# A change to a kernel

A Trainium2 kernel in raw Bass. Each change is traced through the code before it is run; then its result is given, and at the end why.

## The inputs

From the reference program:

~~~python
kernel_name = 'mk_adj_preln_d2_adj_r2_13f6dd'
~~~

The reference program's inputs, by name, type and shape:

~~~text
x: float32 [2048, 512]
adj: float32 [2048, 2048]
L0_gnn_adj_scaling_factor: float32 []
L0_gnn_weight: float32 [512, 512]
L0_gnn_wgt_alpha: float32 []
L0_gnn_act_alpha: float32 []
L0_gnn_act_alpha2: float32 []
~~~

## The kernel

This version passes the check below.

~~~python
import numpy as np
import concourse.bass as bass
from concourse import mybir
from contextlib import ExitStack
P = 128
N = 2048
D = 512
T = N // P
KD = D // P
W = N // 2
B = W // P
UNITS = 2 * T
PAIR = 2 * N
RING = 4
AHEAD = 12
ACT_LEVELS = 2 ** 4 - 1
WGT_LEVELS = 2 ** 3 - 1
SA = 256.0
SG = 256.0
SZ = 32.0
GROUPS = (0, 2, 4, 8, 12, T)
LATE_GROUPS = (0, 13, T)
LATE_SUMS = (0, 1, 2, 3)
MAGIC = 1.5 * 2.0 ** 23
EPS = 1e-5
def gnn_kernel(nc, x, adj, adj_scale, weight, wgt_alpha, act_alpha, act_alpha2, out):
    f32, f16 = mybir.dt.float32, mybir.dt.float16
    ALU, ACT, AXIS = mybir.AluOpType, mybir.ActivationFunctionType, mybir.AxisListType
    ds = bass.ds
    ctx = ExitStack()
    with ctx:
        def sb(name, cols, dt=f32):
            return ctx.enter_context(nc.sbuf_tensor(name, [P, cols], dt))
        def pb(name, cols, dt=f32):
            return ctx.enter_context(nc.psum_tensor(name, [P, cols], dt))
        def sem(name):
            return ctx.enter_context(nc.semaphore(name))
        at = sb("at", T * PAIR, f16)
        feat = sb("feat", T * D)
        featp = feat[:, :].bitcast(f16)
        small = sb("small", T * D, f16)
        a_in = sb("a_in", 4 * W)
        zp = a_in[:, :].bitcast(f16)
        split = sb("split", 2 * 2 * W, f16)
        splitf = split[:, :].bitcast(f32)
        tmp = sb("tmp", 2 * D)
        ident = sb("ident", P, f16)
        ident32 = sb("ident32", P)
        mean_of = sb("mean_of", P)
        scal = sb("scal", 4)
        rec = sb("rec", 4)
        cst = sb("cst", 8)
        c_act, c_sup, c_out, c_wgt = cst[:, 0:1], cst[:, 1:2], cst[:, 2:3], cst[:, 3:4]
        b_wgt = cst[:, 4:5]
        st = sb("st", 8 * 6)
        mv = sb("mv", T * 2)
        mv3 = mv[:, :].rearrange("p (t two) -> p t two", two=2)
        pause = sb("pause", 1)
        var = sb("var", 2 * T)
        inv = sb("inv", 2 * T)
        nt1 = sb("nt1", 2 * T)
        nt2 = sb("nt2", 2 * T)
        rowsum = sb("rowsum", UNITS)
        mask = sb("mask", T)
        rd = sb("rd", T)
        shift = sb("shift", T)
        cz = sb("cz", T)
        wstat = sb("wstat", 4)
        colp = sb("colp", UNITS * B)
        late_shift = sb("late_shift", T)
        cols = sb("cols", T)
        def late(tile, off, cols, dt):
            v = at[:, tile * PAIR + off:tile * PAIR + off + cols * (2 if dt == f32 else 1)]
            return v.bitcast(f32) if dt == f32 else v
        w_raw = late(14, 0, KD * D, f32)
        w_int = late(13, 0, KD * D, f16)
        hq = [late(13, 2048 + 1024 * k, 2 * D, f16) for k in range(2)]
        xq = [late(12, 2048 * k, 2 * D, f32) for k in range(2)]
        sq = [late(11, 2048 * k, 2 * D, f32) for k in range(2)]
        hT = [late(10, 1024 * k, 2 * D, f16) for k in range(2)]
        ps_a = pb("ps_a", 2 * D)
        ps_b = pb("ps_b", 2 * D)
        ps_p = pb("ps_p", 2 * D)
        ps_h = pb("ps_h", D)
        ps_m = pb("ps_m", D)
        BANK = [ps_a[:, 0:D], ps_a[:, D:2 * D], ps_b[:, 0:D], ps_b[:, D:2 * D], ps_h[:, :], ps_m[:, :],
                ps_p[:, 0:D], ps_p[:, D:2 * D]]
        def turn_bank(u):
            return ps_p if u < 2 else ps_b if u % 2 == 0 else ps_a
        def turn_before(u):
            return 0 if u in (0, 2) else u - 1 if u > 3 else 1 if u == 1 else 0
        hT_ps_bank = [ps_h[:, :].bitcast(f16), ps_m[:, :].bitcast(f16)]
        def sup_banks(m):
            return ps_b if m % 2 == 0 else ps_a
        def l0_bank(r):
            if r >= 14:
                return (ps_h, ps_m)[r - 14][:, :]
            return ps_p[:, (r % 2) * D:(r % 2 + 1) * D]
        scal_in = sem("scal_in")
        w_in = [sem("w_in0"), sem("w_in1")]
        x_in = [sem(f"x_in{n}") for n in range(T // 2)]
        a_arr = [sem(f"a_arr{k}") for k in range(AHEAD)]
        s_pre = [sem(f"s_pre{k}") for k in range(2)]
        s_arr = [sem(f"s_arr{k}") for k in range(4)]
        x1_stored = [sem(f"x1_stored{t}") for t in range(T)]
        x1_back = [sem(f"x1_back{k}") for k in range(4)]
        out_stored = sem("out_stored")
        consts = sem("consts")
        chain = sem("chain")
        var_ready = sem("var_ready")
        sd_ready = sem("sd_ready")
        wst_ready = sem("wst_ready")
        wst_ps = sem("wst_ps")
        w_scaled = sem("w_scaled")
        w_ready = sem("w_ready")
        c_wgt_ready = sem("c_wgt_ready")
        shift_ready = sem("shift_ready")
        xn_ready = sem("xn_ready")
        hq_ready = sem("hq_ready")
        hT_ps = sem("hT_ps")
        hT_ready = sem("hT_ready")
        sup_ps = sem("sup_ps")
        sup_out = sem("sup_out")
        sup_rounded = sem("sup_rounded")
        sq_ready = sem("sq_ready")
        turned = sem("turned")
        rs_done = sem("rs_done")
        athi = sem("athi")
        atlo = sem("atlo")
        prod_done = sem("prod_done")
        x1_ready = sem("x1_ready")
        gt_ready = sem("gt_ready")
        ghi = sem("ghi")
        late_ready = sem("late_ready")
        g_ready = sem("g_ready")
        sum_ready = sem("sum_ready")
        shi = sem("shi")
        slo = sem("slo")
        half_used = sem("half_used")
        z_ps = sem("z_ps")
        zhi = sem("zhi")
        z_ready = sem("z_ready")
        y_done = sem("y_done")
        y_out = sem("y_out")
        block = ctx.enter_context(nc.Block())
        x_tiles = x.rearrange("(t p) d -> p t d", p=P)
        out_tiles = out.rearrange("(t p) d -> p t d", p=P)
        feat3 = feat[:, :].rearrange("p (t d) -> p t d", d=D)
        at4 = at[:, :].rearrange("p (r two i) -> p r two i", two=2, i=N)
        def unit_in(u):
            if RING <= u < AHEAD:
                return late((9, 8, 7, 15)[(u - RING) // 2], u % 2 * 2 * W, W, f32)
            return a_in[:, (u % RING) * W:(u % RING + 1) * W]
        def before(u):
            return u - AHEAD if u < AHEAD + RING else u - RING
        def sum_in(v):
            if v == 0:
                return splitf[:, W:2 * W]
            if v == 1:
                return tmp[:, :]
            k = (v - 2) % 4
            return a_in[:, k * W:(k + 1) * W]
        def sum_arrival(v):
            return s_pre[v] if v < 2 else s_arr[(v - 2) % 4]
        def sum_arrivals(v):
            return 16 if v < 2 else 16 * ((v - 2) // 4 + 1)
        def used(v):
            return v - v // T + 1
        def part(k, lo):
            return split[:, (2 * k + lo) * W:(2 * k + lo + 1) * W]
        def at_half(r, lo, h):
            return at[:, r * PAIR + lo * N + h * W:r * PAIR + lo * N + (h + 1) * W]
        def at_block(r, lo, j):
            return at[:, ds(r * PAIR + lo * N + j * P, P)]
        def at_across(h, lo, j):
            return at4[:, B * h:B * (h + 1), lo, j * P:(j + 1) * P]
        def g_part(t, lo):
            return featp[:, ds(t * 2 * D + lo * D, D)]
        def z_part(j, lo):
            if j < B:
                return small[:, (2 * j + lo) * D:(2 * j + lo + 1) * D]
            return zp[:, (2 * (j - B) + lo) * D:(2 * (j - B) + lo + 1) * D]
        def arr_sem(u):
            return a_arr[u] if u < AHEAD else a_arr[u % RING]
        TURNS = {r: [2 * r + 4, 2 * r + 5] for r in range(4, T - 2)}
        TURNS.update({1: [4, 5, 6], 2: [7, 8], 3: [9, 10, 11]})
        def arrivals(u):
            return 16 if u < AHEAD else 16 * ((u - AHEAD) // RING + 2)
        @block.sync
        def _(sp):
            def load_x(n):
                sp.dma_start(feat3[:, 2 * n:2 * n + 2, :], x_tiles[:, 2 * n:2 * n + 2, :]).then_inc(x_in[n], 16)
            def rows(u):
                sp.dma_start(unit_in(u), adj[(u // 2) * P:(u // 2 + 1) * P, (u % 2) * W:(u % 2 + 1) * W])\
                  .then_inc(arr_sem(u), 16)
            def rows_again(u):
                sp.wait_ge(turned, before(u) + 1)
                sp.wait_ge(rs_done, before(u) + 1)
                rows(u)
            def store_x1(t):
                sp.wait_ge(x1_ready, t + 1)
                sp.dma_start(out_tiles[:, t:t + 1, :], feat3[:, t:t + 1, :]).then_inc(x1_stored[t], 16)
            def sums(v):
                h, j = v // T, v % T
                sp.dma_start(sum_in(v), adj[j * P:(j + 1) * P, h * W:(h + 1) * W]).then_inc(sum_arrival(v), 16)
            for h in range(2):
                sp.dma_start(w_raw[:, 2 * h * D:2 * (h + 1) * D].rearrange("p (k d) -> p k d", d=D),
                             weight.rearrange("(k p) d -> p k d", p=P)[:, 2 * h:2 * h + 2, :]).then_inc(w_in[h], 16)
            for n in range(4):
                load_x(n)
            rows(0)
            rows(1)
            for n in range(4, T // 2):
                load_x(n)
            for u in range(2, AHEAD):
                rows(u)
            sums(0)
            sums(1)
            for u in range(AHEAD, UNITS):
                rows_again(u)
                if u % 2 and u >= 13:
                    store_x1((u - 13) // 2)
            store_x1(10)
            for v in range(2, 6):
                sp.wait_ge(turned, UNITS - 6 + v + 1)
                sp.wait_ge(rs_done, UNITS - 6 + v + 1)
                sums(v)
            store_x1(11)
            store_x1(12)
            for v in range(6, UNITS):
                if v in (6, 7, 8):
                    store_x1(v + 7)
                sp.wait_ge(slo, v - 3)
                sums(v)
            sp.wait_ge(z_ps, 2 * B)
            for k in range(4):
                for t in range(4 * k, 4 * k + 4):
                    sp.wait_ge(x1_stored[t], 16)
                sp.dma_start(feat3[:, 4 * k:4 * k + 4, :], out_tiles[:, 4 * k:4 * k + 4, :]).then_inc(x1_back[k], 16)
            for t in range(T):
                sp.wait_ge(y_out, t + 1)
                sp.dma_start(out_tiles[:, t:t + 1, :], feat3[:, t:t + 1, :]).then_inc(out_stored, 16)
            sp.wait_ge(out_stored, 16 * T)
        @block.gpsimd
        def _(pool):
            nc.gpsimd.memset(mean_of[:, :], 1.0 / P).then_inc(consts, 1)
            nc.gpsimd.memset(ident32[:, :], 0.0).then_inc(consts, 1)
            pool.wait_ge(consts, 2)
            nc.gpsimd.affine_select(out=ident32[:, :], in_=ident32[:, :], compare_op=ALU.not_equal, fill=1.0,
                                    base=0, pattern=[[-1, P]], channel_multiplier=1).then_inc(consts, 1)
            pool.wait_ge(consts, 3)
            nc.gpsimd.tensor_copy(ident[:, :], ident32[:, :]).then_inc(consts, 1)
        @block.scalar
        def _(act):
            for n, v in ((2, act_alpha), (1, wgt_alpha), (3, act_alpha2), (0, adj_scale)):
                act.dma_start(scal[:, n:n + 1], v.partition_broadcast(P)).then_inc(scal_in, 16)
            def root(n, a, b):
                act.wait_ge(var_ready, n)
                nc.scalar.activation(nt1[:, a:b], var[:, a:b], ACT.Sqrt).then_inc(sd_ready, 1)
            def group_root(g):
                root(g + 1, GROUPS[g] + (g > 0), GROUPS[g + 1] + 1)
            def late_sqrt(g):
                root(6 + g, 0 if g == 0 else T + LATE_GROUPS[g], T + LATE_GROUPS[g + 1])
            def row_sum(u):
                act.wait_ge(arr_sem(u), arrivals(u))
                act.wait_ge(turned, u + 1)
                nc.scalar.activation(unit_in(u), unit_in(u), ACT.Copy, accum_out=rowsum[:, u:u + 1]).then_inc(rs_done, 1)
            def hi_turned(u):
                act.wait_ge(turned, u + 1)
                nc.scalar.activation(at_half(u // 2, 0, u % 2), turn_bank(u)[:, :], ACT.Copy, scale=SA)\
                  .then_inc(athi, 1)
            def normalise(n):
                if 2 * n in GROUPS:
                    act.wait_ge(shift_ready, GROUPS.index(2 * n) + 1)
                if n >= 2:
                    act.wait_ge(hq_ready, n - 1)
                for t in (2 * n, 2 * n + 1):
                    last = nc.scalar.activation(xq[n % 2][:, (t % 2) * D:(t % 2 + 1) * D], feat[:, t * D:(t + 1) * D],
                                                ACT.Relu, bias=shift[:, t:t + 1], scale=rd[:, t:t + 1])
                last.then_inc(xn_ready, 1)
            def copy_transposes(m):
                act.wait_ge(hT_ps, m + 1)
                if m >= 2:
                    act.wait_ge(sup_ps, m - 1)
                nc.scalar.activation(hT[m % 2], hT_ps_bank[m % 2], ACT.Relu, scale=-1.0).then_inc(hT_ready, 1)
            def scale_support(m):
                act.wait_ge(sup_ps, m + 1)
                if m >= 2:
                    act.wait_ge(sup_rounded, m - 1)
                nc.scalar.activation(sq[m % 2], sup_banks(m)[:, :], ACT.Relu, scale=c_sup).then_inc(sup_out, 1)
            def scale_weights(h):
                act.wait_ge(c_wgt_ready, 1)
                half = w_raw[:, 2 * h * D:2 * (h + 1) * D]
                nc.scalar.activation(half, half, ACT.Identity, bias=b_wgt, scale=c_wgt).then_inc(w_scaled, 1)
            def g_tile(t):
                act.wait_ge(late_ready, 1 + (t >= LATE_GROUPS[1]))
                if t >= 2:
                    act.wait_ge(g_ready, t - 1)
                else:
                    act.wait_ge(slo, 2)
                nc.scalar.activation(tmp[:, (t % 2) * D:(t % 2 + 1) * D], feat[:, t * D:(t + 1) * D], ACT.Relu,
                                     bias=late_shift[:, t:t + 1], scale=rd[:, t:t + 1]).then_inc(gt_ready, 1)
            def g_hi(t):
                act.wait_ge(x1_stored[t], 16)
                act.wait_ge(gt_ready, t + 1)
                nc.scalar.activation(g_part(t, 0), tmp[:, (t % 2) * D:(t % 2 + 1) * D], ACT.Copy).then_inc(ghi, 1)
            def sum_hi(v):
                act.wait_ge(sum_ready, v + 1)
                if v >= 2 and (v - 2) % T == T - 1:
                    act.wait_ge(z_ps, B * ((v - 2) // T + 1))
                elif v >= 2:
                    act.wait_ge(half_used, used(v - 2))
                nc.scalar.activation(part(v % 2, 0), sum_in(v), ACT.Copy).then_inc(shi, 1)
            def z_hi(t):
                act.wait_ge(z_ps, t + 1)
                nc.scalar.activation(z_part(t, 0), BANK[t % B], ACT.Copy, scale=cz[:, t:t + 1]).then_inc(zhi, 1)
            group_root(0)
            normalise(0)
            scale_weights(0)
            group_root(1)
            scale_weights(1)
            normalise(1)
            copy_transposes(0)
            group_root(2)
            copy_transposes(1)
            normalise(2)
            scale_support(0)
            hi_turned(0)
            normalise(3)
            copy_transposes(2)
            group_root(3)
            scale_support(1)
            hi_turned(1)
            copy_transposes(3)
            for n in range(4, T // 2):
                if n == 5:
                    group_root(4)
                normalise(n)
                scale_support(n - 2)
                copy_transposes(n)
            scale_support(T // 2 - 2)
            scale_support(T // 2 - 1)
            hi_turned(2)
            hi_turned(3)
            for u in range(4, UNITS):
                hi_turned(u)
                if u < 8:
                    row_sum(2 * u - 8)
                    row_sum(2 * u - 7)
                else:
                    row_sum(u)
                if u == 22:
                    sum_hi(0)
                if u == 26:
                    sum_hi(1)
            late_sqrt(0)
            g_tile(0)
            g_hi(0)
            g_tile(1)
            g_hi(1)
            late_sqrt(1)
            for v in range(2, T):
                g_tile(v)
                sum_hi(v)
                g_hi(v)
            sum_hi(T)
            for t in range(B - 1):
                z_hi(t)
            sum_hi(T + 1)
            z_hi(B - 1)
            for v in range(T + 2, UNITS):
                sum_hi(v)
            for t in range(B, T):
                z_hi(t)
        @block.vector
        def _(dve):
            count = [0]
            def link(ins, fill=None):
                ins.then_inc(chain, 1)
                count[0] += 1
                if fill:
                    fill()
                dve.wait_ge(chain, count[0])
            def rsqrt(n, s, fill=()):
                fill = list(fill) + [None] * (4 - len(fill))
                dve.wait_ge(sd_ready, n)
                link(nc.vector.reciprocal(s(inv), s(nt1)), fill[0])
                link(nc.vector.tensor_tensor(s(nt2), s(inv), s(inv), ALU.mult), fill[1])
                link(nc.vector.tensor_tensor(s(nt2), s(nt2), s(var), ALU.mult), fill[2])
                link(nc.vector.tensor_scalar(s(nt2), s(nt2), -0.5, 1.5, ALU.mult, ALU.add), fill[3])
            def stats(t):
                return st[:, 24 + 6 * (t % 4):30 + 6 * (t % 4)]
            def bn(t):
                if t % 2 == 0:
                    dve.wait_ge(x_in[t // 2], 16)
                return nc.vector.bn_stats(stats(t), feat[:, t * D:(t + 1) * D])
            def aggr(n, fill=None):
                for t in (2 * n, 2 * n + 1):
                    last = nc.vector.bn_aggr(mv[:, 2 * t:2 * t + 2], stats(t))
                link(last, fill)
            def group_var(a, b):
                nc.vector.tensor_scalar(var[:, a + 1:b + 1], mv3[:, a:b, 1], EPS, None, ALU.add).then_inc(var_ready, 1)
            def group_scale(n, fill=()):
                a, b = GROUPS[n], GROUPS[n + 1]
                skip = 1 if a else 0
                fill = list(fill) + [None] * (6 - len(fill))
                rsqrt(n + 1, lambda t: t[:, a + skip:b + 1], fill[:4])
                link(nc.vector.scalar_tensor_tensor(rd[:, a:b], inv[:, a + 1:b + 1], c_act, nt2[:, a + 1:b + 1],
                                                    ALU.mult, ALU.mult), fill[4])
                link(nc.vector.scalar_tensor_tensor(shift[:, a:b], mv3[:, a:b, 0], -1.0, rd[:, a:b],
                                                    ALU.mult, ALU.mult), fill[5])
                nc.vector.tensor_scalar(shift[:, a:b], shift[:, a:b], float(ACT_LEVELS), None, ALU.add)\
                  .then_inc(shift_ready, 1)
            def quantise(n):
                dve.wait_ge(xn_ready, n + 1)
                if n >= 2:
                    dve.wait_ge(hT_ps, n - 1)
                nc.vector.tensor_scalar(hq[n % 2], xq[n % 2], -(MAGIC + ACT_LEVELS), MAGIC, ALU.add, ALU.add)\
                  .then_inc(hq_ready, 1)
            def round_support(m):
                dve.wait_ge(sup_out, m + 1)
                nc.vector.tensor_scalar(small[:, 2 * m * D:2 * (m + 1) * D], sq[m % 2], MAGIC, -MAGIC,
                                        ALU.add, ALU.add).then_inc(sup_rounded, 1)
            def clip_support(m):
                dve.wait_ge(sup_rounded, m + 1)
                both = small[:, 2 * m * D:2 * (m + 1) * D]
                nc.vector.tensor_scalar(both, both, float(ACT_LEVELS), None, ALU.min).then_inc(sq_ready, 1)
            def round_weights(h):
                dve.wait_ge(w_scaled, h + 1)
                return nc.vector.tensor_scalar(w_int[:, 2 * h * D:2 * (h + 1) * D], w_raw[:, 2 * h * D:2 * (h + 1) * D],
                                               MAGIC, -MAGIC, ALU.add, ALU.add)
            def weights_out(h):
                half = w_int[:, 2 * h * D:2 * (h + 1) * D]
                nc.vector.tensor_scalar(half, half, float(WGT_LEVELS), float(-WGT_LEVELS), ALU.min, ALU.max)\
                  .then_inc(w_ready, 1)
            def column_sum(u):
                dve.wait_ge(athi, u + 1)
                nc.vector.tensor_reduce(colp[:, u * B:(u + 1) * B],
                                        turn_bank(u)[:, :].rearrange("p (b i) -> p b i", i=P), AXIS.X, ALU.add)
            def column_sum_late(u):
                both = at4[:, u // 2, :, (u % 2) * W:(u % 2 + 1) * W].rearrange("p two (b i) -> p b two i", i=P)
                return nc.vector.tensor_reduce(colp[:, u * B:(u + 1) * B], both, AXIS.XY, ALU.add)
            def lo_turned(u):
                dve.wait_ge(athi, u + 1)
                nc.vector.scalar_tensor_tensor(at_half(u // 2, 1, u % 2), turn_bank(u)[:, :], SA,
                                               at_half(u // 2, 0, u % 2), ALU.mult, ALU.subtract).then_inc(atlo, 1)
            for k in range(KD):
                if k % 2 == 0:
                    dve.wait_ge(w_in[k // 2], 16)
                last = nc.vector.bn_stats(st[:, 6 * k:6 * k + 6], w_raw[:, k * D:(k + 1) * D])
            link(last)
            nc.vector.bn_aggr(wstat[:, 0:2], st[:, 0:6 * KD]).then_inc(wst_ready, 1)
            bn(0)
            dve.wait_ge(wst_ready, 1)
            dve.wait_ge(wst_ps, 1)
            link(nc.vector.tensor_tensor(wstat[:, 2:3], wstat[:, 0:1], ps_m[:, 0:1], ALU.subtract))
            nc.vector.scalar_tensor_tensor(wstat[:, 3:4], wstat[:, 2:3], wstat[:, 2:3], wstat[:, 1:2],
                                           ALU.mult, ALU.add).then_inc(wst_ready, 1)
            link(bn(1))
            aggr(0)
            dve.wait_ge(scal_in, 64)
            nc.vector.reciprocal(rec[:, :], scal[:, :])
            dve.wait_ge(wst_ps, 2)
            nc.vector.tensor_scalar(var[:, 0:1], ps_m[:, 1:2], float(D * D) / float(D * D - 1), None, ALU.mult)
            group_var(GROUPS[0], GROUPS[1])
            def scales():
                nc.vector.tensor_scalar(c_act, rec[:, 2:3], -float(ACT_LEVELS), None, ALU.mult)
                nc.vector.tensor_scalar(c_sup, scal[:, 2:3], scal[:, 1:2], 1.0 / WGT_LEVELS, ALU.mult, ALU.mult)
            def more_scales():
                nc.vector.tensor_scalar(c_out, rec[:, 0:1], scal[:, 0:1], scal[:, 3:4], ALU.mult, ALU.mult)
            def weights_scale():
                link(nc.vector.tensor_tensor(inv[:, 0:1], inv[:, 0:1], nt2[:, 0:1], ALU.mult))
                link(nc.vector.tensor_scalar(c_wgt, inv[:, 0:1], rec[:, 1:2], float(WGT_LEVELS), ALU.mult, ALU.mult))
                nc.vector.tensor_scalar(b_wgt, ps_m[:, 0:1], c_wgt, -1.0, ALU.mult, ALU.mult).then_inc(c_wgt_ready, 1)
            def last_scales():
                nc.vector.tensor_scalar(c_sup, c_sup, rec[:, 3:4], None, ALU.mult)
                nc.vector.tensor_scalar(c_out, c_out, 1.0 / (ACT_LEVELS * SA), None, ALU.mult)
            group_scale(0, [scales, more_scales])
            weights_scale()
            last_scales()
            bn(2)
            link(bn(3))
            aggr(1)
            group_var(GROUPS[1], GROUPS[2])
            bn(4)
            quantise(0)
            group_scale(1)
            link(round_weights(0), lambda: bn(5))
            weights_out(0)
            link(round_weights(1), lambda: bn(6))
            weights_out(1)
            aggr(2)
            link(bn(7))
            aggr(3)
            group_var(GROUPS[2], GROUPS[3])
            quantise(1)
            group_scale(2, [lambda: bn(8), None, lambda: bn(9)])
            aggr(4, lambda: bn(10))
            link(bn(11))
            aggr(5)
            group_var(GROUPS[3], GROUPS[4])
            quantise(2)
            round_support(0)
            lo_turned(0)
            group_scale(3, [lambda: clip_support(0), None, lambda: bn(12)])
            quantise(3)
            link(bn(13), lambda: round_support(1))
            aggr(6, lambda: clip_support(1))
            lo_turned(1)
            bn(14)
            link(bn(15))
            aggr(7)
            group_var(GROUPS[4], GROUPS[5])
            quantise(4)
            round_support(2)
            group_scale(4, [lambda: clip_support(2)])
            for n in range(5, T // 2):
                quantise(n)
                round_support(n - 2)
                clip_support(n - 2)
            for m in range(T // 2 - 2, T // 2):
                round_support(m)
                clip_support(m)
            lo_turned(2)
            lo_turned(3)
            def x1_tile(r):
                dve.wait_ge(prod_done, r + 1)
                xr = feat[:, r * D:(r + 1) * D]
                nc.vector.scalar_tensor_tensor(xr, l0_bank(r), c_out, xr, ALU.mult, ALU.add).then_inc(x1_ready, 1)
                dve.wait_ge(x1_ready, r + 1)
                link(nc.vector.bn_stats(stats(r), xr))
                nc.vector.bn_aggr(mv[:, 2 * r:2 * r + 2], stats(r))
            def turned_out(u):
                column_sum(u)
                lo_turned(u)
            def late_var(g):
                a, b = LATE_GROUPS[g], LATE_GROUPS[g + 1]
                link(nc.vector.memset(pause[:, :], 0.0))
                nc.vector.tensor_scalar(var[:, T + a:T + b], mv3[:, a:b, 1], EPS, None, ALU.add).then_inc(var_ready, 1)
            def late_scale(g):
                a, b = LATE_GROUPS[g], LATE_GROUPS[g + 1]
                first = 0 if g == 0 else T + a
                rsqrt(6 + g, lambda t: t[:, first:T + b])
                link(nc.vector.tensor_tensor(inv[:, first:T + b], inv[:, first:T + b], nt2[:, first:T + b], ALU.mult))
                if g == 0:
                    link(nc.vector.tensor_tensor(inv[:, 0:T], inv[:, 0:T], mask[:, :], ALU.mult))
                    nc.vector.tensor_scalar(cz[:, :], inv[:, 0:T], 0.5 * SZ / (SA * SG), None, ALU.mult)
                link(nc.vector.scalar_tensor_tensor(rd[:, a:b], inv[:, T + a:T + b], SG, inv[:, a:b],
                                                    ALU.mult, ALU.mult))
                nc.vector.scalar_tensor_tensor(late_shift[:, a:b], mv3[:, a:b, 0], -1.0, rd[:, a:b],
                                               ALU.mult, ALU.mult).then_inc(late_ready, 1)
            def g_low(t):
                dve.wait_ge(ghi, t + 1)
                nc.vector.tensor_tensor(g_part(t, 1), tmp[:, (t % 2) * D:(t % 2 + 1) * D], g_part(t, 0),
                                        ALU.subtract).then_inc(g_ready, 1)
            def sum_unit(v):
                h, j = v // T, v % T
                u = sum_in(v)
                u3 = u.rearrange("p (t i) -> p t i", i=P)
                dve.wait_ge(sum_arrival(v), sum_arrivals(v))
                link(nc.vector.scalar_tensor_tensor(u3, u3, SA, at_across(h, 0, j), ALU.mult, ALU.add))
                last = nc.vector.tensor_tensor(u3, u3, at_across(h, 1, j), ALU.add)
                if j // B == h:
                    link(last)
                    diag = u[:, (j % B) * P:(j % B + 1) * P]
                    last = nc.vector.scalar_tensor_tensor(diag, ident[:, :], 2 * SA, diag, ALU.mult, ALU.add)
                last.then_inc(sum_ready, 1)
            def sum_lo(v):
                dve.wait_ge(shi, v + 1)
                nc.vector.tensor_tensor(part(v % 2, 1), sum_in(v), part(v % 2, 0), ALU.subtract).then_inc(slo, 1)
            def z_lo(t):
                dve.wait_ge(zhi, t + 1)
                nc.vector.scalar_tensor_tensor(z_part(t, 1), BANK[t % B], cz[:, t:t + 1], z_part(t, 0),
                                               ALU.mult, ALU.subtract).then_inc(z_ready, 1)
            for r in range(1, 14):
                now = TURNS[r]
                turned_out(now[0])
                x1_tile(r - 1)
                for u in now[1:]:
                    turned_out(u)
                if r - 4 in LATE_SUMS:
                    column_sum_late(r - 4)
                if r == 8:
                    sum_unit(0)
                if r == 9:
                    sum_lo(0)
                if r == 10:
                    sum_unit(1)
                if r == 11:
                    sum_lo(1)
            a, b = LATE_SUMS[0] * B, (LATE_SUMS[-1] + 1) * B
            link(nc.vector.memset(pause[:, :], 0.0))
            link(nc.vector.tensor_scalar(colp[:, a:b], colp[:, a:b], 1.0 / SA, None, ALU.mult))
            nc.vector.tensor_reduce(cols[:, :], colp[:, :].rearrange("p (r t) -> p t r", t=T), AXIS.X, ALU.add)
            rs3 = rowsum[:, :].rearrange("p (t two) -> p t two", two=2)
            dve.wait_ge(rs_done, UNITS)
            link(nc.vector.tensor_tensor(nt2[:, 0:T], rs3[:, :, 0], rs3[:, :, 1], ALU.add))
            link(nc.vector.tensor_tensor(nt2[:, 0:T], nt2[:, 0:T], cols[:, :], ALU.add))
            link(nc.vector.tensor_scalar(nt2[:, 0:T], nt2[:, 0:T], 0.5, 1.0, ALU.mult, ALU.add))
            link(nc.vector.tensor_scalar(mask[:, :], nt2[:, 0:T], 0.0, None, ALU.is_gt))
            nc.vector.tensor_scalar(var[:, 0:T], nt2[:, 0:T], 1e-30, None, ALU.max)
            late_var(0)
            late_scale(0)
            x1_tile(13)
            g_low(0)
            sum_unit(2)
            g_low(1)
            x1_tile(14)
            sum_unit(3)
            x1_tile(15)
            late_var(1)
            late_scale(1)
            sum_lo(2)
            g_low(2)
            for v in range(3, T):
                if v + 1 < T:
                    sum_unit(v + 1)
                sum_lo(v)
                g_low(v)
            sum_unit(T)
            sum_unit(T + 1)
            sum_lo(T)
            for t in range(B - 1):
                z_lo(t)
            sum_lo(T + 1)
            z_lo(B - 1)
            sum_unit(T + 2)
            for v in range(T + 2, UNITS):
                if v + 1 < UNITS:
                    sum_unit(v + 1)
                sum_lo(v)
            for t in range(B, T):
                z_lo(t)
            for t in range(T):
                dve.wait_ge(y_done, t + 1)
                dve.wait_ge(x1_back[t // 4], 16)
                xr = feat[:, t * D:(t + 1) * D]
                nc.vector.scalar_tensor_tensor(xr, BANK[t % 2], 1.0 / (SA * SZ), xr, ALU.mult, ALU.add)\
                  .then_inc(y_out, 1)
        @block.tensor
        def _(pe):
            pe.wait_ge(consts, 4)
            for n, col in enumerate((0, 3)):
                pe.wait_ge(wst_ready, n + 1)
                nc.tensor.matmul(ps_m[:, n:n + 1], mean_of[:, :], wstat[:, col:col + 1], start=True, stop=True)\
                  .then_inc(wst_ps, 1)
            def keep_warm(products):
                for _ in range(products):
                    nc.tensor.matmul(ps_a[:, D:D + P], mean_of[:, :], mean_of[:, :], start=True, stop=True)
            def support(m):
                pe.wait_ge(hT_ready, m + 1)
                if m >= 2:
                    pe.wait_ge(sup_out, m - 1)
                for t in range(2):
                    for k in range(KD):
                        last = nc.tensor.matmul(sup_banks(m)[:, t * D:(t + 1) * D],
                                                hT[m % 2][:, (t * KD + k) * P:(t * KD + k + 1) * P],
                                                w_int[:, k * D:(k + 1) * D], start=(k == 0), stop=(k == KD - 1))
                last.then_inc(sup_ps, 1)
            def transpose_rows(n):
                pe.wait_ge(hq_ready, n + 1)
                if n == 1:
                    pe.wait_ge(c_wgt_ready, 1)
                if n >= 2:
                    pe.wait_ge(hT_ready, n - 1)
                for k in range(2 * KD):
                    last = nc.tensor.transpose(hT_ps_bank[n % 2][:, k * P:(k + 1) * P], hq[n % 2][:, k * P:(k + 1) * P],
                                               ident[:, :])
                last.then_inc(hT_ps, 1)
            def turn(u):
                pe.wait_ge(arr_sem(u), arrivals(u))
                if turn_before(u):
                    pe.wait_ge(atlo, turn_before(u))
                if u in (2, 3):
                    pe.wait_ge(sup_out, T // 2 - 3 + u)
                for k in range(B):
                    last = nc.tensor.transpose(turn_bank(u)[:, k * P:(k + 1) * P], unit_in(u)[:, k * P:(k + 1) * P],
                                               ident32[:, :])
                last.then_inc(turned, 1)
            def layer0(r, js):
                if js[0] == 0:
                    if 2 <= r < 14:
                        pe.wait_ge(x1_ready, r - 1)
                    pe.wait_ge(atlo, 2 * r + 2)
                for j in js:
                    if r == 0 and j % 2 == 0:
                        pe.wait_ge(sq_ready, j // 2 + 1)
                    for lo in range(2):
                        last = nc.tensor.matmul(l0_bank(r), at_block(r, lo, j), small[:, j * D:(j + 1) * D],
                                                start=(j == 0 and lo == 0), stop=(j == T - 1 and lo == 1))
                if js[-1] == T - 1:
                    last.then_inc(prod_done, 1)
            keep_warm(14)
            transpose_rows(0)
            keep_warm(4)
            transpose_rows(1)
            pe.wait_ge(w_ready, 2)
            support(0)
            turn(0)
            transpose_rows(2)
            support(1)
            turn(1)
            transpose_rows(3)
            support(2)
            transpose_rows(4)
            support(3)
            transpose_rows(5)
            layer0(0, [0, 1])
            support(4)
            transpose_rows(6)
            layer0(0, [2, 3])
            support(5)
            transpose_rows(7)
            layer0(0, [4, 5])
            support(6)
            layer0(0, [6, 7])
            support(7)
            layer0(0, [8, 9])
            turn(2)
            layer0(0, [10, 11])
            turn(3)
            layer0(0, [12, 13, 14, 15])
            for r in range(1, 14):
                now = TURNS[r]
                turn(now[0])
                layer0(r, list(range(0, 4)))
                turn(now[1])
                layer0(r, list(range(4, 10)))
                if len(now) > 2:
                    turn(now[2])
                layer0(r, list(range(10, T)))
            layer0(14, list(range(T)))
            layer0(15, list(range(T)))
            def second(h, first, k, j, v):
                pe.wait_ge(slo, v + 1)
                if h == 0:
                    pe.wait_ge(g_ready, j + 1)
                for t in (0, 1, 2, 3, 6, 7, 4, 5) if first and h == 0 else range(B):
                    if first:
                        if h == 0:
                            if t == 0:
                                pe.wait_ge(atlo, UNITS)
                            if t >= 4:
                                pe.wait_ge(x1_ready, (15, 16, 13, 14)[t - 4])
                        else:
                            pe.wait_ge(z_ready, t + 1)
                    for lo, g_lo in ((0, 0), (0, 1), (1, 0)):
                        last = nc.tensor.matmul(BANK[t], part(k, lo)[:, t * P:(t + 1) * P], g_part(j, g_lo),
                                                start=(first and lo + g_lo == 0), stop=False)
                last.then_inc(half_used, 1)
            def second_last(h, k, j, v):
                pe.wait_ge(slo, v + 1)
                if h == 0:
                    pe.wait_ge(g_ready, j + 1)
                for t in range(B):
                    for lo, g_lo in ((0, 0), (0, 1), (1, 0)):
                        last = nc.tensor.matmul(BANK[t], part(k, lo)[:, t * P:(t + 1) * P], g_part(j, g_lo),
                                                start=False, stop=(lo == 1))
                    last.then_inc(z_ps, 1)
            def sweep(h):
                v = T * h
                second(h, True, 0, 0, v)
                second(h, False, 1, 1, v + 1)
                with pe.Fori(1, T // 2 - 1) as c:
                    for k in range(2):
                        second(h, False, k, 2 * c + k, v + 2 * c + k)
                second(h, False, 0, T - 2, v + T - 2)
                second_last(h, 1, T - 1, v + T - 1)
            sweep(0)
            sweep(1)
            def third(c, n, first):
                t = 2 * c + n
                if first:
                    pe.wait_ge(z_ready, B + n + 1)
                else:
                    pe.wait_ge(y_out, t - 1)
                for j in range(T):
                    if first and j >= B:
                        pe.wait_ge(z_ready, j + 1)
                    for lo, z_lo in ((0, 0), (0, 1), (1, 0)):
                        last = nc.tensor.matmul(BANK[n], at_block(t, lo, j), z_part(j, z_lo),
                                                start=(j == 0 and lo + z_lo == 0), stop=(j == T - 1 and lo == 1))
                last.then_inc(y_done, 1)
            third(0, 0, True)
            third(0, 1, True)
            with pe.Fori(1, T // 2) as c:
                for n in range(2):
                    third(c, n, False)
_INS = ["x", "adj", "L0_gnn_adj_scaling_factor", "L0_gnn_weight", "L0_gnn_wgt_alpha", "L0_gnn_act_alpha",
        "L0_gnn_act_alpha2"]
def kernel(**inputs):
    import concourse.bacc as bacc
    from concourse.bass_utils import run_bass_kernel_spmd
    nc = bacc.Bacc("TRN2", target_bir_lowering=False, num_devices=1)
    arrays, args = {}, []
    for name in _INS:
        a = np.ascontiguousarray(inputs[name])
        if a.ndim == 0:
            a = a.reshape(1)
        arrays[f"in_{name}"] = a
        args.append(nc.dram_tensor(f"in_{name}", a.shape, mybir.dt.from_np(a.dtype), kind="ExternalInput").ap())
    args.append(nc.dram_tensor("out_0", (N, D), mybir.dt.float32, kind="ExternalOutput").ap())
    gnn_kernel(nc, *args)
    r = run_bass_kernel_spmd(nc, [arrays], core_ids=[0])
    return r.results[0]["out_0"]
~~~

## The check

Each version is built for the chip and then run in the instruction-level simulator with its race detector on. The run must end, and the outputs must be finite and agree with the reference within bounds. A version can fail by a data race, a semaphore race, a deadlock, NaN or inf, wrong values, a read of memory that it has not written, or a refusal by the build. The simulator fills memory that was never written with NaN and refuses most reads of bytes that still belong to an earlier tile.

## Change 1, to the kernel above

~~~diff
--- before.py
+++ after.py
@@ -21,6 +21,8 @@
 GROUPS = (0, 2, 4, 8, 12, T)
 LATE_GROUPS = (0, 13, T)
 LATE_SUMS = (0, 1, 2, 3)
+MOVED = tuple(range(5, 28, 2))
+TURNED = tuple(u for u in range(UNITS) if u not in MOVED)
 MAGIC = 1.5 * 2.0 ** 23
 EPS = 1e-5
 def gnn_kernel(nc, x, adj, adj_scale, weight, wgt_alpha, act_alpha, act_alpha2, out):
@@ -75,6 +77,9 @@
         w_raw = late(14, 0, KD * D, f32)
         w_int = late(13, 0, KD * D, f16)
         hq = [late(13, 2048 + 1024 * k, 2 * D, f16) for k in range(2)]
+        acc = late(15, 0, W, f32)
+        def stage(u, lo):
+            return late(14, 2048 * (MOVED.index(u) % 2) + lo * W, W, f16)
         xq = [late(12, 2048 * k, 2 * D, f32) for k in range(2)]
         sq = [late(11, 2048 * k, 2 * D, f32) for k in range(2)]
         hT = [late(10, 1024 * k, 2 * D, f16) for k in range(2)]
@@ -85,10 +90,16 @@
         ps_m = pb("ps_m", D)
         BANK = [ps_a[:, 0:D], ps_a[:, D:2 * D], ps_b[:, 0:D], ps_b[:, D:2 * D], ps_h[:, :], ps_m[:, :],
                 ps_p[:, 0:D], ps_p[:, D:2 * D]]
+        def turn_no(u):
+            if u == "acc":
+                return turn_no(29) + 1
+            return TURNED.index(u) + (u > 29)
         def turn_bank(u):
-            return ps_p if u < 2 else ps_b if u % 2 == 0 else ps_a
+            k = turn_no(u)
+            return ps_p if k < 2 else ps_b if k % 2 == 0 else ps_a
         def turn_before(u):
-            return 0 if u in (0, 2) else u - 1 if u > 3 else 1 if u == 1 else 0
+            k = turn_no(u)
+            return k - 1 if k > 3 else 1 if k == 1 else 0
         hT_ps_bank = [ps_h[:, :].bitcast(f16), ps_m[:, :].bitcast(f16)]
         def sup_banks(m):
             return ps_b if m % 2 == 0 else ps_a
@@ -126,6 +137,11 @@
         turned = sem("turned")
         rs_done = sem("rs_done")
         athi = sem("athi")
+        zeroed = sem("zeroed")
+        acc_done = sem("acc_done")
+        hi_ready = sem("hi_ready")
+        lo_ready = sem("lo_ready")
+        at_moved = [[sem(f"at_moved{k}{lo}") for lo in range(2)] for k in range(2)]
         atlo = sem("atlo")
         prod_done = sem("prod_done")
         x1_ready = sem("x1_ready")
@@ -149,7 +165,7 @@
         at4 = at[:, :].rearrange("p (r two i) -> p r two i", two=2, i=N)
         def unit_in(u):
             if RING <= u < AHEAD:
-                return late((9, 8, 7, 15)[(u - RING) // 2], u % 2 * 2 * W, W, f32)
+                return late((9, 8, 7, 6)[(u - RING) // 2], u % 2 * 2 * W, W, f32)
             return a_in[:, (u % RING) * W:(u % RING + 1) * W]
         def before(u):
             return u - AHEAD if u < AHEAD + RING else u - RING
@@ -182,8 +198,14 @@
             return zp[:, (2 * (j - B) + lo) * D:(2 * (j - B) + lo + 1) * D]
         def arr_sem(u):
             return a_arr[u] if u < AHEAD else a_arr[u % RING]
-        TURNS = {r: [2 * r + 4, 2 * r + 5] for r in range(4, T - 2)}
-        TURNS.update({1: [4, 5, 6], 2: [7, 8], 3: [9, 10, 11]})
+        TURNS = {r: [2 * r + 4] for r in range(2, 12)}
+        TURNS.update({1: [4, 6], 12: [28, 29, "acc"], 13: [30, 31]})
+        ROW_SUMS = {4: [0, 1], 6: [2, 3], 8: [4, 6], 10: [8, 10], "acc": []}
+        MOVES = {r: [2 * r + 5] if r > 1 else [5, 7] for r in range(1, 12)}
+        def wait_moved(engine, u):
+            k = MOVED.index(u)
+            for lo in range(2):
+                engine.wait_ge(at_moved[k % 2][lo], 16 * (k // 2 + 1))
         def arrivals(u):
             return 16 if u < AHEAD else 16 * ((u - AHEAD) // RING + 2)
         @block.sync
@@ -194,9 +216,22 @@
                 sp.dma_start(unit_in(u), adj[(u // 2) * P:(u // 2 + 1) * P, (u % 2) * W:(u % 2 + 1) * W])\
                   .then_inc(arr_sem(u), 16)
             def rows_again(u):
-                sp.wait_ge(turned, before(u) + 1)
-                sp.wait_ge(rs_done, before(u) + 1)
+                free_slot(before(u))
                 rows(u)
+            def free_slot(u):
+                if u in MOVED:
+                    sp.wait_ge(lo_ready, MOVED.index(u) + 1)
+                    sp.wait_ge(acc_done, MOVED.index(u) + 1)
+                else:
+                    sp.wait_ge(turned, turn_no(u) + 1)
+                    sp.wait_ge(rs_done, TURNED.index(u) + 1)
+            def move(u):
+                for lo, ready in ((0, hi_ready), (1, lo_ready)):
+                    sp.wait_ge(ready, MOVED.index(u) + 1)
+                    if u == 13:
+                        free_slot(10 + lo)
+                    sp.dma_start_transpose(at_half(u // 2, lo, u % 2).rearrange("p (b i) -> p b i", i=P), stage(u, lo))\
+                      .then_inc(at_moved[MOVED.index(u) % 2][lo], 16)
             def store_x1(t):
                 sp.wait_ge(x1_ready, t + 1)
                 sp.dma_start(out_tiles[:, t:t + 1, :], feat3[:, t:t + 1, :]).then_inc(x1_stored[t], 16)
@@ -216,14 +251,18 @@
                 rows(u)
             sums(0)
             sums(1)
-            for u in range(AHEAD, UNITS):
+            for u in range(AHEAD, AHEAD + 4):
                 rows_again(u)
-                if u % 2 and u >= 13:
-                    store_x1((u - 13) // 2)
-            store_x1(10)
+            for r in range(1, 12):
+                if r >= 4:
+                    rows_again(2 * r + 8)
+                store_x1(r - 1)
+                for u in MOVES[r]:
+                    move(u)
+                if r >= 4:
+                    rows_again(2 * r + 9)
             for v in range(2, 6):
-                sp.wait_ge(turned, UNITS - 6 + v + 1)
-                sp.wait_ge(rs_done, UNITS - 6 + v + 1)
+                free_slot(UNITS - 6 + v)
                 sums(v)
             store_x1(11)
             store_x1(12)
@@ -250,6 +289,15 @@
                                     base=0, pattern=[[-1, P]], channel_multiplier=1).then_inc(consts, 1)
             pool.wait_ge(consts, 3)
             nc.gpsimd.tensor_copy(ident[:, :], ident32[:, :]).then_inc(consts, 1)
+            nc.gpsimd.memset(colp[:, :], 0.0).then_inc(zeroed, 1)
+            for k, u in enumerate(MOVED):
+                pool.wait_ge(arr_sem(u), arrivals(u))
+                if k == 0:
+                    pool.wait_ge(lo_ready, 1)
+                    nc.gpsimd.tensor_scalar(acc, unit_in(u), 0.0, 1.0, ALU.add, ALU.mult).then_inc(acc_done, 1)
+                else:
+                    pool.wait_ge(acc_done, k)
+                    nc.gpsimd.tensor_tensor(acc, acc, unit_in(u), ALU.add).then_inc(acc_done, 1)
         @block.scalar
         def _(act):
             for n, v in ((2, act_alpha), (1, wgt_alpha), (3, act_alpha2), (0, adj_scale)):
@@ -263,10 +311,21 @@
                 root(6 + g, 0 if g == 0 else T + LATE_GROUPS[g], T + LATE_GROUPS[g + 1])
             def row_sum(u):
                 act.wait_ge(arr_sem(u), arrivals(u))
-                act.wait_ge(turned, u + 1)
+                act.wait_ge(turned, turn_no(u) + 1)
                 nc.scalar.activation(unit_in(u), unit_in(u), ACT.Copy, accum_out=rowsum[:, u:u + 1]).then_inc(rs_done, 1)
+            def hi_rows(u):
+                k = MOVED.index(u)
+                act.wait_ge(arr_sem(u), arrivals(u))
+                if k < 2:
+                    act.wait_ge(w_ready, 2)
+                else:
+                    wait_moved(act, MOVED[k - 2])
+                nc.scalar.activation(stage(u, 0), unit_in(u), ACT.Copy, scale=SA, accum_out=rowsum[:, u:u + 1])\
+                  .then_inc(hi_ready, 1)
             def hi_turned(u):
-                act.wait_ge(turned, u + 1)
+                act.wait_ge(turned, turn_no(u) + 1)
+                if u == 12:
+                    act.wait_ge(rs_done, TURNED.index(10) + 1)
                 nc.scalar.activation(at_half(u // 2, 0, u % 2), turn_bank(u)[:, :], ACT.Copy, scale=SA)\
                   .then_inc(athi, 1)
             def normalise(n):
@@ -342,16 +401,20 @@
             scale_support(T // 2 - 1)
             hi_turned(2)
             hi_turned(3)
-            for u in range(4, UNITS):
-                hi_turned(u)
-                if u < 8:
-                    row_sum(2 * u - 8)
-                    row_sum(2 * u - 7)
-                else:
-                    row_sum(u)
-                if u == 22:
+            for r in range(1, 14):
+                for u in TURNS[r]:
+                    if u == 28:
+                        wait_moved(act, MOVED[-2])
+                        wait_moved(act, MOVED[-1])
+                    if u != "acc":
+                        hi_turned(u)
+                    for w in ROW_SUMS.get(u, [u]):
+                        row_sum(w)
+                for u in MOVES.get(r, []):
+                    hi_rows(u)
+                if r == 9:
                     sum_hi(0)
-                if u == 26:
+                if r == 11:
                     sum_hi(1)
             late_sqrt(0)
             g_tile(0)
@@ -434,14 +497,17 @@
                 nc.vector.tensor_scalar(half, half, float(WGT_LEVELS), float(-WGT_LEVELS), ALU.min, ALU.max)\
                   .then_inc(w_ready, 1)
             def column_sum(u):
-                dve.wait_ge(athi, u + 1)
+                dve.wait_ge(athi, TURNED.index(u) + 1)
                 nc.vector.tensor_reduce(colp[:, u * B:(u + 1) * B],
                                         turn_bank(u)[:, :].rearrange("p (b i) -> p b i", i=P), AXIS.X, ALU.add)
             def column_sum_late(u):
                 both = at4[:, u // 2, :, (u % 2) * W:(u % 2 + 1) * W].rearrange("p two (b i) -> p b two i", i=P)
                 return nc.vector.tensor_reduce(colp[:, u * B:(u + 1) * B], both, AXIS.XY, ALU.add)
             def lo_turned(u):
-                dve.wait_ge(athi, u + 1)
+                dve.wait_ge(athi, TURNED.index(u) + 1)
+                if u == 12:
+                    dve.wait_ge(acc_done, MOVED.index(11) + 1)
+                    dve.wait_ge(lo_ready, MOVED.index(11) + 1)
                 nc.vector.scalar_tensor_tensor(at_half(u // 2, 1, u % 2), turn_bank(u)[:, :], SA,
                                                at_half(u // 2, 0, u % 2), ALU.mult, ALU.subtract).then_inc(atlo, 1)
             for k in range(KD):
@@ -531,8 +597,19 @@
                 link(nc.vector.bn_stats(stats(r), xr))
                 nc.vector.bn_aggr(mv[:, 2 * r:2 * r + 2], stats(r))
             def turned_out(u):
-                column_sum(u)
-                lo_turned(u)
+                if u == "acc":
+                    dve.wait_ge(turned, turn_no(u) + 1)
+                    nc.vector.tensor_reduce(colp[:, MOVED[0] * B:(MOVED[0] + 1) * B],
+                                            turn_bank(u)[:, :].rearrange("p (b i) -> p b i", i=P), AXIS.X, ALU.add)\
+                      .then_inc(atlo, 1)
+                else:
+                    column_sum(u)
+                    lo_turned(u)
+            def lo_rows(u):
+                dve.wait_ge(hi_ready, MOVED.index(u) + 1)
+                nc.vector.scalar_tensor_tensor(stage(u, 1), unit_in(u), SA, stage(u, 0), ALU.mult, ALU.subtract)\
+                  .then_inc(lo_ready, 1)
+            dve.wait_ge(zeroed, 1)
             def late_var(g):
                 a, b = LATE_GROUPS[g], LATE_GROUPS[g + 1]
                 link(nc.vector.memset(pause[:, :], 0.0))
@@ -578,6 +655,8 @@
                 x1_tile(r - 1)
                 for u in now[1:]:
                     turned_out(u)
+                for u in MOVES.get(r, []):
+                    lo_rows(u)
                 if r - 4 in LATE_SUMS:
                     column_sum_late(r - 4)
                 if r == 8:
@@ -593,7 +672,10 @@
             link(nc.vector.tensor_scalar(colp[:, a:b], colp[:, a:b], 1.0 / SA, None, ALU.mult))
             nc.vector.tensor_reduce(cols[:, :], colp[:, :].rearrange("p (r t) -> p t r", t=T), AXIS.X, ALU.add)
             rs3 = rowsum[:, :].rearrange("p (t two) -> p t two", two=2)
-            dve.wait_ge(rs_done, UNITS)
+            dve.wait_ge(rs_done, len(TURNED))
+            dve.wait_ge(hi_ready, len(MOVED))
+            moved_sums = rs3[:, MOVED[0] // 2:MOVED[-1] // 2 + 1, 1]
+            link(nc.vector.tensor_scalar(moved_sums, moved_sums, 1.0 / SA, None, ALU.mult))
             link(nc.vector.tensor_tensor(nt2[:, 0:T], rs3[:, :, 0], rs3[:, :, 1], ALU.add))
             link(nc.vector.tensor_tensor(nt2[:, 0:T], nt2[:, 0:T], cols[:, :], ALU.add))
             link(nc.vector.tensor_scalar(nt2[:, 0:T], nt2[:, 0:T], 0.5, 1.0, ALU.mult, ALU.add))
@@ -668,20 +750,28 @@
                                                ident[:, :])
                 last.then_inc(hT_ps, 1)
             def turn(u):
-                pe.wait_ge(arr_sem(u), arrivals(u))
+                if u == "acc":
+                    pe.wait_ge(acc_done, len(MOVED))
+                else:
+                    pe.wait_ge(arr_sem(u), arrivals(u))
                 if turn_before(u):
                     pe.wait_ge(atlo, turn_before(u))
                 if u in (2, 3):
                     pe.wait_ge(sup_out, T // 2 - 3 + u)
+                source = acc if u == "acc" else unit_in(u)
                 for k in range(B):
-                    last = nc.tensor.transpose(turn_bank(u)[:, k * P:(k + 1) * P], unit_in(u)[:, k * P:(k + 1) * P],
+                    last = nc.tensor.transpose(turn_bank(u)[:, k * P:(k + 1) * P], source[:, k * P:(k + 1) * P],
                                                ident32[:, :])
                 last.then_inc(turned, 1)
             def layer0(r, js):
                 if js[0] == 0:
                     if 2 <= r < 14:
                         pe.wait_ge(x1_ready, r - 1)
-                    pe.wait_ge(atlo, 2 * r + 2)
+                    if 2 * r + 1 in MOVED:
+                        pe.wait_ge(atlo, turn_no(2 * r) + 1)
+                        wait_moved(pe, 2 * r + 1)
+                    else:
+                        pe.wait_ge(atlo, turn_no(2 * r + 1) + 1)
                 for j in js:
                     if r == 0 and j % 2 == 0:
                         pe.wait_ge(sq_ready, j // 2 + 1)
@@ -724,7 +814,8 @@
                 now = TURNS[r]
                 turn(now[0])
                 layer0(r, list(range(0, 4)))
-                turn(now[1])
+                if len(now) > 1:
+                    turn(now[1])
                 layer0(r, list(range(4, 10)))
                 if len(now) > 2:
                     turn(now[2])
@@ -739,7 +830,7 @@
                     if first:
                         if h == 0:
                             if t == 0:
-                                pe.wait_ge(atlo, UNITS)
+                                pe.wait_ge(atlo, len(TURNED) + 1)
                             if t >= 4:
                                 pe.wait_ge(x1_ready, (15, 16, 13, 14)[t - 4])
                         else:
~~~

### Trace

1. The diff in order.
- New lists: `MOVED` = 5,7,…,27 (12 units) and `TURNED` = 0,1,2,3,4,6,…,28,29,30,31 (20 units).
- `acc` takes `at` tile 15, f16 columns 0..2047. `stage` takes tile 14 in two 2048-column slots, hi and lo of 1024 each.
- `turn_no`, `turn_bank` and `turn_before` renumber the turns, and five names add eight semaphores.
- Units 10 and 11 land in tile 6 instead of 15.
- `TURNS`, `ROW_SUMS`, `MOVES` and `wait_moved` are new or rewritten.
- SP: `free_slot`, `move` (DMA transposes) and a rebuilt load loop.
- Pool: zeroes `colp` and sums the moved units into `acc`.
- ACT: `hi_rows` and a new loop. DVE: waits on new counts, `lo_rows`, the `acc` reduce and `moved_sums`.
- PE: `turn("acc")`, new `layer0` waits, and `len(TURNED) + 1` in the sweep.

2. Turn numbers. `TURNED.index(28)` = 16, so 28→16, 29→17, acc→18, 30→19, 31→20. PE issues 4,6 at r=1, then 8…26, then 28,29,acc, then 30,31, the same sequence. Banks: 28 ps_b, 29 ps_a, acc ps_b, 30 ps_a, 31 ps_b. Does each turn wait for its bank's last user? acc waits `atlo` 17, which covers 28. 30 waits 18, which covers 29. 31 waits 20, which covers acc (19), since the acc reduce increments `atlo`. The total of 21 equals `len(TURNED) + 1`. `turn_before` gives 0,1,0,0 for numbers 0..3, as the old one did.

3. `athi` and `rs_done` skip acc. ACT's row sums run 0,1 | 2,3 | 4,6 | 8,10 | 12 … 28 | 29 | none | 30 | 31, which is `TURNED` order, so `TURNED.index(u) + 1` names the right increment. The final wait of 20 matches.

4. Tile 14. `w_raw` fills all 4096 columns. Its last reader is `round_weights(1)`, linked before the second `w_ready`; `hi_rows` waits `w_ready` 2 for k<2. For k=2 (unit 9) it waits both `at_moved[0]` semaphores at 16, so the DMA has read the slot. `lo_rows` inherits this through `hi_ready`. At the end `hi_turned(28)` first waits units 25 and 27 (96 on each), and `lo_turned(28)` follows `athi`. No overlap is left open.

5. Can two transfers share an `at_moved` semaphore in flight? move(k+2) needs `hi_ready` k+3, which ACT gives only after move k completed on both parts. Hi and lo have separate semaphores. Each wait therefore has one set of increments behind it.

6. Tile 6. Unit 10 holds columns 0..2047, unit 11 holds 2048..4095. `hi_turned(12)` writes 0..1023: it waits `rs_done` 8, and row_sum(10) itself followed the turn. `lo_turned(12)` writes 2048..3071, inside unit 11: it waits `acc_done` 4 and `lo_ready` 4. move(13) writes 1024..2047 after `free_slot(10)` and 3072..4095 after `free_slot(11)`.

7. move(15) writes tile 7, where units 8 and 9 sit, with no wait of its own. Is that a race? SP has passed `rs_done` 8 and `turned` 8 (unit 8 is number 6) and `acc_done`/`lo_ready` 4 (unit 9 is third). Tiles 8 and 9 (units 6,7 and 4,5) are covered likewise, and so are the writes of units 14, 16 and 18 on ACT and DVE. The suspicion falls away.

8. Tiles 10 to 13 held hT, sq, xq, hq and w_int. move(21)…move(27) follow `hi_ready` and `lo_ready`; ACT had by then waited on turns issued after support(7), and DVE had finished its quantising. Ordered.

9. `acc`. Tile 15 has no early tenant now. Pool waits `acc_done` k before each in-place add. PE waits 12 before reading. `hi_turned(30)` overwrites tile 15 only after `turned` 20, past acc's 19.

10. Ring loads. Unit 16 reuses 12 after `turned` 9 and `rs_done` 9. Unit 17 reuses 13 after `lo_ready` 5 and `acc_done` 5; `lo_ready` implies ACT's read ended. Unit 29 reuses 25, unit 31 reuses 27. sums(2..5) reuse 28..31 under `free_slot`. Arrivals for 13 on `a_arr[1]` are 32, the second load there.

11. Deadlock. Rows 12..15 need `rs_done` 4, given in ACT's r=1 before hi_rows(5). SP then needs x1_ready 1, done by DVE before lo_rows(5). A middle trip, r=4: rows 16 needs turn 12 (loaded already), store 3 needs layer0(3), which needs move(7) from SP's r=1; move(13) needs lo_rows(13) at DVE's r=4. hi_rows(13) needs move(9) of r=2. Last, r=11: 30 and 31 load after 26 and 27; ACT's r=12 needs move(27), which depends on x1 of row 10 only. Turns 28 and 29 were loaded at r=10. sum_hi(0) at r=9 follows sum_unit(0) at r=8; sum_hi(1) at r=11 follows r=10. No cycle appears.

12. Readers of moved data. `layer0(2)` waits `atlo` 5 and `wait_moved(5)`; `layer0(13)` waits `atlo` 16 and unit 27; row 14 waits 18, row 15 waits 21. DVE's `sum_unit(8)` reads odd halves with no `at_moved` wait: it follows `x1_tile(15)`, whose `prod_done` comes after PE waited on every move. `sum_unit(0)` and `(1)` read only even halves, all turned by r=8.

13. Values. `hi_rows` accumulates SA·adj; `moved_sums` is rs3[:, 2:14, 1], exactly units 5..27 odd, scaled by 1/SA after `hi_ready` 12. `colp` is zeroed and waited on before DVE writes; acc goes to unit 5's columns, an odd unit, so it lands in column blocks 8..15 and the other moved entries stay zero. `column_sum_late` touches units 0..3 only, still scaled by 1/SA.

14. Transpose. [128,1024] f16 into [p,b,i] gives out[p,b,i]=in[i,128b+p], the layout of the PE turns. The Trainium skill's DMA page asks for HWDGE, an SBUF destination, 2 bytes, partitions a multiple of 16 and one transposing stream: all moves are on SP. The exact argument convention of `dma_start_transpose` is not printed. The `scalar_tensor_tensor` in `lo_rows` and the Pool ops use SBUF only, starting at partition 0.

15. Weighing. No fault was found. The riskiest access is the transposes' writes into tiles 6 to 9 over early units, closed by `free_slot(10 + lo)` and cumulative counts. The remaining doubt is the transpose builder's shape convention. The forecast is that it passes.

Verdict before the run: it passes the check (chance of passing: 82 in 100).

### Result

The version passed the check. It also gave the right result on a Trainium2 chip.

## Why change 1 passed

A near version failed with a data race:

~~~text
RaceCondition: Single-core race (core 0)
WRITE(at) without proper synchronization with prior op READ(at) which is DVE instruction #142, but this WRITE is only synchronized with DVE instructions through #140.
Prior Instruction I-1123 : DVE TensorScalarPtr wait:S[hi_ready]>=4 out=[dt.float16@at_set+60416:[[65536, 128], [1, 1024]]] in=[dt.float32@at_set+13312:[[32768, 128], [1, 1024]], 256, dt.float16@at_set+59392:[[65536, 128], [1, 1024]]] op0=AluOpType.mult reverse0=False op1=AluOpType.subtract reverse1=False apply_transpose=False is_tensor_scalar_addr=False is_scalar_tensor_tensor=True is_tensor_tensor_scan=False negate_second_output=False  update:S[lo_ready]++1
[cut]
~~~

From that version to this one:

~~~diff
--- before.py
+++ after.py
@@ -508,4 +508,5 @@
                 if u == 12:
                     dve.wait_ge(acc_done, MOVED.index(11) + 1)
+                    dve.wait_ge(lo_ready, MOVED.index(11) + 1)
                 nc.vector.scalar_tensor_tensor(at_half(u // 2, 1, u % 2), turn_bank(u)[:, :], SA,
                                                at_half(u // 2, 0, u % 2), ALU.mult, ALU.subtract).then_inc(atlo, 1)
@@ -672,5 +673,8 @@
             nc.vector.tensor_reduce(cols[:, :], colp[:, :].rearrange("p (r t) -> p t r", t=T), AXIS.X, ALU.add)
             rs3 = rowsum[:, :].rearrange("p (t two) -> p t two", two=2)
-            dve.wait_ge(rs_done, UNITS)
+            dve.wait_ge(rs_done, len(TURNED))
+            dve.wait_ge(hi_ready, len(MOVED))
+            moved_sums = rs3[:, MOVED[0] // 2:MOVED[-1] // 2 + 1, 1]
+            link(nc.vector.tensor_scalar(moved_sums, moved_sums, 1.0 / SA, None, ALU.mult))
             link(nc.vector.tensor_tensor(nt2[:, 0:T], rs3[:, :, 0], rs3[:, :, 1], ALU.add))
             link(nc.vector.tensor_tensor(nt2[:, 0:T], nt2[:, 0:T], cols[:, :], ALU.add))
~~~

The place most easily broken is tile 6 of `at`. Change 1 lands units 10 and 11 there, and `lo_turned(12)` later writes f16 columns 2048 to 3071 of that tile, the first half of unit 11. Three engines read unit 11 first: ACT in `hi_rows(11)`, Pool in its sum, DVE in `lo_rows(11)`. `acc_done` 4 covers Pool. `dve.wait_ge(lo_ready, MOVED.index(11) + 1)` covers DVE's own read, and ACT's through the `hi_ready` wait before it.

The near version lacked that line. Its message names the reader: `S[hi_ready]>=4`, input at `at_set+13312` in f32 units, which is 6 × 2048 + 1024, unit 11. The writer is not named; it is likely `lo_turned(12)`, whose output starts at f16 24576 + 2048, the same byte. The message says the write was synchronised only through DVE #140 while the read was #142, so the checker did not take program order on DVE as ordering. That rule is read from the message, with `lo_turned(12)` as the writer. The Trainium skill's VectorE page says the next operation waits for the pipe to empty, but adds that one which is not held starts earlier, and the stale same-engine cases it measures are read-after-write. Harm on a chip from this write-after-read is therefore not shown; not run.

The kernel before the change had neither `lo_rows` nor units 10 and 11 in tile 6.

The trace in hindsight. The forecast was right. Step 6 decided it: it placed `lo_turned(12)` inside unit 11 and named both `acc_done` 4 and `lo_ready` 4, the wait missing from the near version.

Step 2 is false in "31 waits 20": `turn_before(31)` is 20 - 1 = 19, which is exactly acc's `atlo` count. Step 11 is false in "depends on x1 of row 10 only": before move(27) SP also passes `free_slot` for unit 26 (the one for unit 27 comes after the move), and it waits `hi_ready` 12 and `lo_ready` 12; these are met too.

Step 14 rested on the unprinted argument convention of `dma_start_transpose`. The simulator pass and the right result on the chip settle that doubt.

To carry over. When a change gives a buffer's bytes a new early tenant, list every engine that reads the tenant and find a semaphore wait that covers each before the overwrite, or, for reads by the overwriting engine itself, a wait or an explicit drain, since this checker did not count DVE program order.
